# A change to a kernel

A Trainium2 kernel in raw Bass. Each change is traced through the code before it is run; then its result is given, and at the end why.

## The inputs

The reference program's inputs, by name, type and shape:

~~~text
L0_attn_a_x: float32 [16, 256, 128]
L0_attn_a_Wq: float32 [128, 128]
L0_attn_a_bq: float32 [128]
L0_attn_a_Wk: float32 [128, 128]
L0_attn_a_bk: float32 [128]
L0_attn_a_Wv: float32 [128, 128]
L0_attn_a_bv: float32 [128]
L0_attn_b_w_tor: float32 [128, 128]
L0_attn_b_b_tor: float32 [128]
L0_attn_b_in_proj_w: float32 [384, 128]
L0_attn_b_in_proj_b: float32 [384]
L0_attn_b_out_w: float32 [128, 128]
L0_attn_b_out_b: float32 [128]
L0_ffn_Wr: float32 [128, 8]
L0_ffn_Wg: float32 [8, 128, 512]
L0_ffn_Wu: float32 [8, 128, 512]
L0_ffn_Wd: float32 [8, 512, 128]
~~~

## The kernel

This version passes the check below. Parts that the changes do not touch are left out, as marked.

~~~python
from contextlib import ExitStack
import numpy as np
import concourse.bass as bass
from concourse import mybir
F32 = mybir.dt.float32
F32R = mybir.dt.float32r
BF16 = mybir.dt.bfloat16
I32 = mybir.dt.int32
U32 = mybir.dt.uint32
ALU = mybir.AluOpType
ACT = mybir.ActivationFunctionType
X = mybir.AxisListType.X
P = 128
ROWS, POSITIONS, D = 16, 256, 128
TOKENS = ROWS * POSITIONS
TILES = TOKENS // P
HEADS, HD = 16, 8
SCALE = 1.0 / float(np.sqrt(np.float32(HD)))
EPS = 1e-5
BATCH = 4
TB = BATCH * P
QUADS = TILES // BATCH
PAIRS = TILES // 2
EXPERTS, HIDDEN, TOPK = 8, 512, 2
CHUNKS = HIDDEN // P
DEPTH_SCALE = float(1.0 / np.sqrt(12))
REGION = TOKENS + P
STEPS = 71
# ... lines 29 to 36 stand in the diff
    p = np.arange(P)
    c[:, C_IDENT:C_UPPER] = np.eye(P)
    c[:, C_UPPER:C_BIAS] = p[:, None] < p[None, :]
    key = np.arange(32)
    same = (p[:, None] // 16) % 2 == key[None, :] // 16
    turn = (key[None, :] % 16 - p[:, None] % 16) % 16
    near = (turn == 0).astype(np.float32) + (turn == 1) + (turn == 15)
    c[:, C_BIAS:C_EYE] = np.where(same, near, np.float32(-1e30))
    c[:, C_EYE:C_EXPERT] = p[:, None] % 32 == key[None, :]
    c[:, C_EXPERT:C_BASE] = np.arange(EXPERTS)
# ... lines 47 to 55 stand in the diff
        self.sem, self.per = sem, per
    def start(self, eng):
        eng.sem_inc(self.sem, 2 * self.per)
    def wait(self, eng, n, part=None):
        eng.wait_ge(self.sem, n * self.per + (2 * self.per + (self.per if part is None else part)))
    def before(self, eng, n, back):
        eng.wait_ge(self.sem, n * self.per + (3 - back) * self.per)
def settle(k, eng):
    eng.sem_inc(k.idle, 1)
def emptied(eng, sem, n, s, per):
    if s >= 2:
        eng.wait_ge(sem, (n - s % 2) * (per // 2))
# ... lines 68 to 78 left out
def allocate(nc, ctx):
    k = Kernel()
    k.nc = nc
    def sb(name, shape, dt=F32):
        return ctx.enter_context(nc.sbuf_tensor(name, shape, dt))
    k.idle = ctx.enter_context(nc.semaphore("idle"))
    k.used = []
    k.clearing = set()
    def sem(name):
        num = next(n for n in nc.free_semaphores if n not in k.clearing)
        k.used.append(nc.alloc_semaphore(name, num=num))
        return k.used[-1]
    k.sem = sem
    k.wide = [ctx.enter_context(nc.psum_tensor(f"wide{i}", [P, 1024], F32)) for i in range(4)]
    k.bank = [k.wide[i // 2][:, i % 2 * 512:(i % 2 + 1) * 512] for i in range(8)]
    k.stream = sb("stream", [P, TILES, ROW])
    k.const = sb("const", [P, C_END])
    k.ident = k.const[:, C_IDENT:C_UPPER]
    k.upper = sb("upper", [P, P], BF16)
# ... lines 98 to 104 stand in the diff
    k.region = sb("region", [P, EXPERTS], BF16)
    k.wv = [sb("wv_a", [P, D]), sb("wv_b", [P, D])]
    k.wout = sb("wout", [P, D])
    k.wr = sb("wr", [P, EXPERTS])
    k.cols = sb("cols", [P, 4])
    k.rows = sb("rows", [P, D])
# ... lines 111 to 115 left out
def setup(k, d):
    nc = k.nc
    weighed, loaded, staged, folded, bias_there, bias_spread, bias_folded, cleared, evened, summed, parted = (
        k.sem(f"setup_{x}") for x in (
# ... lines 120 to 122 left out
    with ExitStack() as ctx:
        sb = lambda name, shape: ctx.enter_context(nc.sbuf_tensor(f"setup_{name}", shape, F32))
        raw = sb("raw", [P, 6, D])
        cols = sb("cols", [P, 6])
# ... lines 127 to 131 left out
        part = ctx.enter_context(nc.sbuf_tensor("setup_part", [P, 3, D], BF16))
        rest = sb("rest", [P, 2, D])
        spare = sb("spare", [P, SPARE, ROW])
        block = ctx.enter_context(nc.Block(no_gpsimd_drain=True))
# ... lines 136 to 141 left out
        def _(sp):
            for dst, src in first:
                sp.dma_start(dst, src).then_inc(weighed, 16)
            for dst, src in fixed:
                sp.dma_start(dst, src).then_inc(loaded, 16)
            sp.wait_ge(staged, 2)
            for j in range(SPARE):
                sp.dma_start(d.routed[EXPERTS * REGION + j * P:EXPERTS * REGION + (j + 1) * P, :],
                             spare[:, j, :]).then_inc(cleared, 16)
            sp.wait_ge(loaded, 16 * len(fixed))
            sp.wait_ge(cleared, 16 * SPARE)
        @block.tensor
        def _(pe):
            pe.wait_ge(weighed, 16 * len(first))
            nc.tensor.matmul(psF[:, 0:3 * D], raw[:, TORUS, :], raw[:, Q:V + 1, :], start=True, stop=True)
            for j, w in enumerate((Q, K, V)):
                last = nc.tensor.matmul(psB[:, j:j + 1], raw[:, w, :], cols[:, TORUS:TORUS + 1], start=True, stop=True)
            last.then_inc(folded, 1)
            pe.wait_ge(evened, 1)
            nc.tensor.matmul(psE[:, 0:EXPERTS], even[:, :], wr[:, :], start=True, stop=True).then_inc(summed, 1)
            pe.wait_ge(bias_spread, 1)
            nc.tensor.matmul(psB[:, P:2 * P], spread[:, :], k.wout[:, :], start=True, stop=True).then_inc(bias_folded, 1)
        @block.vector
        def _(dve):
# ... lines 166 to 171 left out
                last = nc.vector.memset(empty[:, :, D + 2:ROW], 0.0)
            last.then_inc(staged, 1)
            nc.vector.memset(k.offset[:, :], 0.0)
            dve.wait_ge(weighed, 16 * len(first))
# ... lines 176 to 187 stand in the diff
            nc.vector.tensor_tensor(bias[:, :], psB[:, 2:3], cols[:, V:V + 1], ALU.add).then_inc(bias_there, 1)
            nc.vector.tensor_tensor(k.cols[:, 3:4], psB[:, 1:2], cols[:, K:K + 1], ALU.add).then_inc(bias_there, 1)
# ... lines 190 to 196 stand in the diff
                                  psF[:, 2 * D:3 * D].rearrange("p (i g e) -> p g i e", g=4, e=HD))
            dve.wait_ge(summed, 1)
            nc.vector.tensor_tensor(k.wr[:, :], wr[:, :], psE[:, 0:EXPERTS], ALU.subtract)
            dve.wait_ge(bias_folded, 1)
            nc.vector.tensor_tensor(row[:, :], row[:, :], psB[:, P:2 * P], ALU.add).then_inc(parted, 1)
# ... lines 202 to 214 left out
def crossed(ap, n, tiles):
    return ap.rearrange("(s b m t) c -> m b s (t c)", s=ROWS, b=8, t=tiles)[bass.ds(n, 1)].rearrange("m b s x -> (m b) s x")
def make_table(k, dve, r, ps):
    nc = k.nc
    links = [0]
    def then(ins):
        ins.then_inc(r.table_sem, 1)
        links[0] += 1
        dve.wait_ge(r.table_sem, links[0])
    dve.wait_ge(r.totals, 1)
    then(nc.vector.tensor_copy(r.count_i[:, :], ps[:, 0:EXPERTS]))
    then(nc.vector.tensor_scalar(r.tiles_i[:, :], r.count_i[:, :], P - 1, None, ALU.add))
    then(nc.vector.tensor_scalar(r.tiles_i[:, :], r.tiles_i[:, :], 7, None, ALU.arith_shift_right))
    then(nc.vector.tensor_copy(r.tiles_f[:, :], r.tiles_i[:, :]))
    nc.vector.tensor_scalar(r.jump[:, :], r.tiles_f[:, :], -float(P), float(REGION), ALU.mult, ALU.add)
    then(nc.vector.tensor_tensor_scan(r.upto[:, :], r.tiles_f[:, :], k.tails[:, 0, 0:EXPERTS], 0.0, ALU.add, ALU.add))
    steps = k.const[:, C_STEP:C_ROOT]
    wide = [P, STEPS, EXPERTS]
# ... lines 233 to 238 stand in the diff
    nc.vector.tensor_copy(k.table[:, 0:STEPS, 0], r.row_f[0:1, :])
    nc.vector.memset(r.capped, 0.0)
    then(nc.vector.memset(k.table[:, STEPS:, 0], 0))
    then(nc.vector.tensor_scalar(r.capped[:, BEHIND:BEHIND + STEPS], k.step_expert[0:1, :], float(EXPERTS - 1), None, ALU.min))
    nc.vector.scalar_tensor_tensor(k.table[:, :, 1], r.capped[:, 0:STEPS + BEHIND], float(EXPERTS),
                                   r.capped[:, BEHIND:STEPS + 2 * BEHIND], ALU.mult, ALU.add)
def counted(k, tag, *names):
    return [k.sem(f"{tag}_{x}") for x in names]
def first_layer(k, d):
    nc = k.nc
    tag = "la"
    BLK = 64
# ... lines 251 to 253 left out
    scored, peaked, shifted, flat, risen, mixed, mixed_copied, flipped, inverted, divided, based, summed = counted(
# ... lines 255 to 257 left out
     seen_there, ranked, spotted, placed) = counted(
        k, tag, "stat2", "moments2", "rooted2", "part_rooted2", "normed2", "turned2", "copied2", "logits", "taken", "topped",
        "indexed", "hot", "picked", "seen", "ranked", "spotted", "placed")
    (staged0, staged1, staged2, staged3, weights_high, weights_low, wd_loaded, sent, kept, tails, totals, table_sem, gap, gap_scaled, risen2, cleared,
     o_cleared, weighed) = counted(
# ... lines 263 to 266 left out
    psP, psO, psX = k.bank[4:6], k.bank[6], k.bank[7]
    EARLY = {-4: (0,), -2: (1,), -1: (2, 3), 1: (4, 5), 2: (6, 7)}
    with ExitStack() as ctx:
        sb = lambda name, shape, dt=F32: ctx.enter_context(nc.sbuf_tensor(f"{tag}_{name}", shape, dt))
        two = lambda name, shape, dt=F32: [sb(f"{name}{u}", shape, dt) for u in range(2)]
        each = lambda name, shape: [sb(f"{name}{c}", shape) for c in range(QUADS)]
        stats, mom, root_in, rstd, nmr = (each(x, s) for x, s in (
# ... lines 274 to 276 left out
        norm = sb("norm", [P, BATCH, D])
# ... lines 278 to 284 left out
        side = sb("side", [P, TB])
# ... lines 286 to 290 left out
        hot = two("hot", [P, BATCH, TOPK, EXPERTS])
        both = two("both", [P, BATCH + 1, EXPERTS], BF16)
        spot = sb("spot", [P, BATCH, TOPK, EXPERTS])
        place = sb("place", [P, TILES, TOPK], U32)
        less, rise, total = (two(x, [P, BATCH]) for x in ("less", "rise", "total"))
        stage = [sb(f"stage{u}", [P, HIDDEN]) for u in range(4)]
# ... lines 297 to 302 stand in the diff
        block = ctx.enter_context(nc.Block(no_gpsimd_drain=True))
        @block.sync
        def _(sp):
            def weight(s):
                if s >= 4:
                    sp.wait_ge(weights_low, s - 3)
                sp.dma_start(stage[s % 4][:, :], (d.wg, d.wu)[s % 2][s // 2, :, :]).then_inc(staged[s % 4], 16)
            def keep(c):
                sp.wait_ge(summed, 2 * c + 2)
                sp.dma_start(d.kept[c * TB:(c + 1) * TB, :].rearrange("(t p) c -> p t c", p=P),
                             k.stream[:, c * BATCH:(c + 1) * BATCH, 0:D]).then_inc(kept, 16)
            for s in range(4):
                weight(s)
            for p in range(2 * QUADS + 4):
                c = p // 2
                if 2 * p + 4 < 2 * EXPERTS:
                    weight(2 * p + 4)
                    weight(2 * p + 5)
                if p < EXPERTS:
                    sp.dma_start(k.wd[:, p, :, :], d.wd[p, :, :].rearrange("(j p) c -> p j c", p=P)).then_inc(wd_loaded, 16)
                if p % 2 and 0 <= c - 1 < QUADS:
                    keep(c - 1)
            sp.wait_ge(table_sem, 1)
            for e in range(0, EXPERTS, 2):
                end = sp.value_load(r.count_i[0:1, e:e + 1], min_val=0, max_val=TOKENS)
                sp.dma_start(d.routed[bass.ds(end + e * REGION, P), :], k.tails[:, e, :]).then_inc(tails, 16)
            sp.wait_ge(tails, 16 * EXPERTS)
            sp.wait_ge(kept, 16 * QUADS)
            sp.wait_ge(wd_loaded, 16 * EXPERTS)
        @block.gpsimd
        def _(pool):
            for u in range(2):
                last = nc.gpsimd.memset(stand[u][:, :, :, :, :], 0.0)
            last.then_inc(cleared, 1)
            pool.wait_ge(cleared, 1)
            def root1(c):
                pool.wait_ge(moments, c + 1)
                nc.gpsimd.tensor_scalar(root_in[c][:, 0, :], mom[c][:, :, 1], EPS, None, ALU.add)
                nc.gpsimd.tensor_scalar(root_in[c][:, 1, :], mom[c][:, :, 0], -1.0, None, ALU.mult).then_inc(part_rooted, 1)
# ... lines 342 to 345 left out
                nc.gpsimd.tensor_tensor(nmr[c][:, :], root_in[c][:, 1, :], rstd[c][:, :], ALU.mult).then_inc(rooted, 1)
            def root2(c):
                u = c % 2
                pool.wait_ge(moments2, c + 1)
                rows = k.stream[:, c * BATCH:(c + 1) * BATCH, :]
                nc.gpsimd.tensor_scalar(root_in2[u][:, 0, :], mom2[u][:, :, 1], EPS, None, ALU.add)
                nc.gpsimd.tensor_scalar(root_in2[u][:, 1, :], mom2[u][:, :, 0], -1.0, None, ALU.mult).then_inc(part_rooted2, 1)
# ... lines 353 to 356 left out
                nc.gpsimd.tensor_tensor(rows[:, :, D + 5], root_in2[u][:, 1, :], rows[:, :, D + 4], ALU.mult).then_inc(rooted2, 1)
            def bias_values(c):
                pool.wait_ge(normed, c + 1)
                tile = k.stream[:, c * BATCH:(c + 1) * BATCH, 0:D]
                nc.gpsimd.tensor_tensor(tile, tile, k.rows[:, :].unsqueeze(1).to_broadcast([P, BATCH, D]), ALU.add)\
                    .then_inc(based, 1)
# ... lines 363 to 367 left out
            def dispatch(t):
                if t % BATCH == 0:
                    pool.wait_ge(placed, t // BATCH + 1)
                for j in range(TOPK):
                    pool.indirect_dma_start(d.routed[:, :], bass.IndirectOffsetOnAxis(ap=place[:, t, j:j + 1], axis=0),
                                            k.stream[:, t, :], None).then_inc(sent, 16)
# ... lines 374 to 392 left out
            pool.wait_ge(sent, 16 * TOPK * TILES)
        @block.tensor
        def _(pe):
            pe.wait_ge(o_cleared, 1)
# ... lines 397 to 424 left out
            def turn_x2(c):
                pe.wait_ge(summed, 2 * c + 2)
# ... lines 427 to 543 left out
        def _(dve):
# ... lines 545 to 651 left out
            def weigh(c):
# ... lines 653 to 656 left out
                nc.vector.reciprocal(total[u][:, :], total[u][:, :]).then_inc(weighed, 1)
# ... lines 658 to 689 left out
        def _(act):
# ... lines 691 to 699 left out
            def out_xT(c):
# ... lines 701 to 703 left out
                nc.scalar.activation(xT[c % 2][:, :], psP[0], ACT.Copy).then_inc(copied, 1)
            def out_q(c):
# ... lines 706 to 708 left out
                nc.scalar.activation(qT[:, :], psX, ACT.Identity, bias=k.cols[:, 0:1]).then_inc(q_out, 1)
# ... lines 710 to 727 left out
            def out_x2T(c):
# ... lines 729 to 731 left out
                nc.scalar.activation(x2T[:, :], psP[0], ACT.Copy).then_inc(copied2, 1)
            def rise_up(p, gp, w):
# ... lines 734 to 736 left out
                nc.scalar.activation(probT[p % 2][gp][w][:, :], psP[w], ACT.Exp).then_inc(risen, 1)
            def out_side(p):
# ... lines 739 to 741 left out
                nc.scalar.activation(side[:, :], psO, ACT.Copy).then_inc(mixed_copied, 1)
# ... lines 743 to 748 left out
            act.wait_ge(cleared, 2)
# ... lines 750 to 779 left out
            for e in range(1, EXPERTS, 2):
                end = act.value_load(r.count_i[0:1, e:e + 1], min_val=0, max_val=TOKENS)
                act.dma_start(d.routed[bass.ds(end + e * REGION, P), :], k.tails[:, e, :]).then_inc(tails, 16)
def second_layer(k, d):
    nc = k.nc
    tag = "lb"
    BLK = 32
    (stat, moments, rooted, part_rooted, normed, turned, copied, q_ready, q_out, k_ready, k_out, v_ready, v_out) = counted(
        k, tag, "stat", "moments", "rooted", "part_rooted", "normed", "turned", "copied", "q_ready", "q_out", "k_ready",
        "k_out", "v_ready", "v_out")
# ... lines 790 to 810 stand in the diff
        stats2, mom2, root_in2 = (two(x, s) for x, s in (
            ("stats2", [P, BATCH, 6]), ("mom2", [P, BATCH, 2]), ("root_in2", [P, BATCH])))
        norm = sb("norm", [P, BATCH, D])
        xT, qT = two("xT", [P, TB]), sb("qT", [P, TB])
        x2T = sb("x2T", [P, TB])
        kz = two("kz", [P, 4, TB])
        stand = two("stand", [P, BATCH, 4, 4, 4 * (HD + 1)])
# ... lines 818 to 821 left out
        side = sb("side", [P, TB])
# ... lines 823 to 828 left out
        hot = two("hot", [P, BATCH, TOPK, EXPERTS])
        both = two("both", [P, BATCH + 1, EXPERTS], BF16)
        spot = sb("spot", [P, BATCH, TOPK, EXPERTS])
        place = sb("place", [P, TILES, TOPK], U32)
        less, rise, total = (two(x, [P, BATCH]) for x in ("less", "rise", "total"))
# ... lines 834 to 839 stand in the diff
        block = ctx.enter_context(nc.Block(no_gpsimd_drain=True))
        def probT(c, gp, w):
            if w == 0:
                return (probT00, probT10)[gp]
# ... lines 844 to 862 stand in the diff
            for u in range(2):
                last = nc.gpsimd.memset(stand[u][:, :, :, :, :], 0.0)
            last.then_inc(cleared, 1)
            pool.wait_ge(cleared, 1)
            def root1(c):
# ... lines 868 to 870 left out
                nc.gpsimd.tensor_scalar(root_in[u][:, 1, :], mom[u][:, :, 0], -1.0, None, ALU.mult).then_inc(part_rooted, 1)
# ... lines 872 to 877 left out
                nc.gpsimd.tensor_tensor(nmr[u][:, :], root_in[u][:, 1, :], rstd[u][:, :], ALU.mult).then_inc(rooted, 1)
            def root2(c):
                u = c % 2
                pool.wait_ge(moments2, c + 1)
                nc.gpsimd.tensor_tensor(k.stream[:, c * BATCH:(c + 1) * BATCH, D + 4], root_in2[u][:, :],
                                        k.const[:, C_ROOT:C_TOKEN].to_broadcast([P, BATCH]), ALU.pow).then_inc(rooted2, 1)
            def dispatch(t):
                c = t // BATCH
                if t % BATCH == 0:
                    pool.wait_ge(placed, c + 1)
# ... lines 888 to 892 left out
                for j in range(TOPK):
                    pool.indirect_dma_start(d.routed[:, :], bass.IndirectOffsetOnAxis(ap=place[:, t, j:j + 1], axis=0),
                                            k.stream[:, t, :], None).then_inc(sent, 16)
# ... lines 896 to 907 left out
            pool.wait_ge(sent, 16 * TOPK * TILES)
        @block.tensor
        def _(pe):
# ... lines 911 to 915 left out
            pe.wait_ge(o_cleared, 1)
# ... lines 917 to 945 left out
            def turn_x2(c):
                pe.wait_ge(summed, c + 1)
# ... lines 948 to 995 left out
            def turn(c, gp, w):
# ... lines 997 to 1007 left out
                elif w == 0:
                    if c >= 2:
                        pe.wait_ge(summed, c - 1)
# ... lines 1011 to 1042 left out
            def turn_back(c):
                pe.wait_ge(divided, 2 * c + 2)
                pe.wait_ge(risen, min(4 * (c + 2) + 1, 4 * QUADS))
                if c == QUADS - 1:
                    pe.wait_ge(summed, c)
                for t in range(BATCH):
                    last = nc.tensor.transpose(psP[0][:, t * P:(t + 1) * P], mix[c % 2][:, t, :], k.ident)
                last.then_inc(back, 1)
            def map_out(c):
                pe.wait_ge(back_copied, c + 1)
# ... lines 1053 to 1057 left out
                last.then_inc(mapped, 1)
# ... lines 1059 to 1103 left out
        @block.vector
        def _(dve):
            nc.vector.memset(psO, 0.0).then_inc(o_cleared, 1)
            nc.vector.memset(both[0][:, BATCH, :], 0.0)
            dve.wait_ge(cleared, 1)
            for u in range(2):
# ... lines 1110 to 1128 stand in the diff
                    dve.wait_ge(rooted, c - 1)
                for t in range(BATCH):
                    last = nc.vector.bn_aggr(mom[u][:, t, :], stats[u][:, t, :])
                last.then_inc(moments, 1)
            def measure2(c):
                u = c % 2
                dve.wait_ge(summed, c + 1)
# ... lines 1136 to 1145 left out
                nc.vector.tensor_scalar(root_in2[u][:, :], mom2[u][:, :, 1], EPS, None, ALU.add).then_inc(moments2, 1)
# ... lines 1147 to 1158 left out
            def divide(c, w):
# ... lines 1160 to 1163 left out
                nc.vector.reciprocal(inverse, out[:, :, :, HD]).then_inc(inverted, 1)
                dve.wait_ge(inverted, o + 1)
                if c >= 2:
                    dve.wait_ge(back, c - 1)
                nc.vector.tensor_tensor(mix[c % 2][:, 2 * w:2 * w + 2, :].rearrange("p t (i g e) -> p (t i) g e", g=4, e=HD),
                                        out[:, :, :, 0:HD], inverse.unsqueeze(3).to_broadcast([P, 8, 4, HD]), ALU.mult)\
                    .then_inc(divided, 1)
# ... lines 1171 to 1177 stand in the diff
                    .then_inc(taken, 1)
            def route(c):
                u = c % 2
                dve.wait_ge(taken, c + 1)
# ... lines 1182 to 1190 left out
                nc.vector.tensor_tensor(
                    hot[u][:, :, :, :], index[:, :, 0:TOPK].unsqueeze(3).to_broadcast([P, BATCH, TOPK, EXPERTS]),
                    number.unsqueeze(1).unsqueeze(1).to_broadcast([P, BATCH, TOPK, EXPERTS]), ALU.is_equal).then_inc(hot_there, 1)
# ... lines 1194 to 1197 left out
                nc.vector.tensor_tensor(both[u][:, 0:BATCH, :], hot[u][:, :, 0, :], hot[u][:, :, 1, :], ALU.add).then_inc(picked, 1)
# ... lines 1199 to 1206 left out
            def scale_gap(c):
# ... lines 1208 to 1213 left out
                nc.vector.tensor_tensor(less[u][:, :], less[u][:, :], rstd2, ALU.mult).then_inc(gap_scaled, 1)
            def spot_ranks(c):
# ... lines 1216 to 1218 left out
                nc.vector.tensor_tensor(spot[:, :, :, :], hot[u][:, :, :, :],
                                        rank.unsqueeze(2).to_broadcast([P, BATCH, TOPK, EXPERTS]), ALU.mult).then_inc(spotted, 1)
            def find_places(c):
# ... lines 1222 to 1226 left out
                with nc.allow_low_precision(reason="one term of each sum is not zero, a whole number"):
                    nc.vector.tensor_reduce(place[:, c * BATCH:(c + 1) * BATCH, :], spot[:, :, :, :], X, ALU.add)\
                        .then_inc(placed, 1)
            def weigh(c):
                u = c % 2
                dve.wait_ge(risen2, c + 1)
                nc.vector.tensor_scalar(total[u][:, :], rise[u][:, :], 1.0, None, ALU.add).then_inc(weighed, 1)
                dve.wait_ge(weighed, 3 * c + 1)
                nc.vector.reciprocal(total[u][:, :], total[u][:, :]).then_inc(weighed, 1)
# ... lines 1236 to 1238 left out
            for c in range(-5, QUADS + 4):
# ... lines 1240 to 1256 left out
                    measure1(c + 4)
                if 0 <= c - 2 < QUADS:
                    divide(c - 2, 1)
                if 0 <= c < QUADS:
# ... lines 1261 to 1268 stand in the diff
                    shift(c, 1)
                if 0 <= c - 3 < QUADS:
                    scale_gap(c - 3)
            make_table(k, dve, r, psX)
        @block.scalar
        def _(act):
            nc.scalar.activation(k.warm[:, 4:8], k.warm[:, 0:4], ACT.Exp)
            def normalise1(c):
                u = c % 2
                act.wait_ge(rooted, c + 1)
# ... lines 1279 to 1285 stand in the diff
                act.wait_ge(turned, c + 1)
                if c >= 2:
                    act.wait_ge(v_ready, c - 1)
                nc.scalar.activation(xT[c % 2][:, :], psP[0], ACT.Copy).then_inc(copied, 1)
            def out_q(c):
# ... lines 1291 to 1293 left out
                nc.scalar.activation(qT[:, :], psX, ACT.Identity, bias=k.cols[:, 2:3]).then_inc(q_out, 1)
# ... lines 1295 to 1302 left out
            def out_v(c):
# ... lines 1304 to 1306 left out
                for j in range(4):
                    rows = slice(BLK * j, BLK * (j + 1))
# ... lines 1309 to 1312 left out
            def out_x2T(c):
# ... lines 1314 to 1316 left out
                nc.scalar.activation(x2T[:, :], psP[1], ACT.Copy).then_inc(copied2, 1)
            def out_back(c):
                act.wait_ge(back, c + 1)
                if c >= 1:
                    act.wait_ge(mapped, c)
                nc.scalar.activation(mixT[:, :], psP[0], ACT.Copy).then_inc(back_copied, 1)
            def rise_up(c, gp, w):
# ... lines 1324 to 1328 left out
                nc.scalar.activation(probT(c, gp, w)[:, :], psP[w], ACT.Exp).then_inc(risen, 1)
            def out_side(c, w):
# ... lines 1331 to 1334 left out
                nc.scalar.activation(side[:, :], psO, ACT.Copy).then_inc(mixed_copied, 1)
# ... lines 1336 to 1338 left out
            act.wait_ge(cleared, 2)
# ... lines 1340 to 1366 left out
            act.wait_ge(table_sem, 1)
            for e in range(1, EXPERTS, 2):
                end = act.value_load(r.count_i[0:1, e:e + 1], min_val=0, max_val=TOKENS)
                act.dma_start(d.routed[bass.ds(end + e * REGION, P), :], k.tails[:, e, :]).then_inc(tails, 16)
# ... lines 1371 to 1376 stand in the diff
    loaded = [k.sem(f"moe_{tag}_loaded{u}") for u in range(4)]
    placed, weighed, normed = sem("placed"), sem("weighed"), sem("normed")
    stored = [k.sem(f"moe_{tag}_stored{u}") for u in range(2)]
    psG, psU = k.bank[0:2], k.bank[2:4]
    psH, psX, psY = k.bank[4], k.bank[5:7], k.bank[7]
    FIRST, PASSES = 4, (STEPS - 6) // 4
    with ExitStack() as ctx:
        sb = lambda name, shape, dt=F32: ctx.enter_context(nc.sbuf_tensor(f"moe_{tag}_{name}", shape, dt))
        rows = [sb(f"rows{u}", [P, ROW]) for u in range(4)]
        place = [sb(f"place{u}", [P, 1], U32) for u in range(4)]
        other = [sb(f"other{u}", [P, 1]) for u in range(4)]
# ... lines 1388 to 1394 left out
        block = ctx.enter_context(nc.Block(no_gpsimd_drain=True))
        @block.sync
        def _(sp):
            def step(n, s):
                row = sp.value_load(k.table[0:1, bass.ds(n, 1), 0:1].rearrange("p a c -> p (a c)"), min_val=0, max_val=REGION_ROWS - P)
                if s >= 4:
                    weighed.before(sp, n, 4)
                    settle(k, sp)
                u = s % 4
                sp.dma_start(rows[u][:, :], d.routed[bass.ds(row, P), :]).then_inc(loaded[u], 16)
            loop(sp, step, FIRST, 4, PASSES, STEPS)
        @block.gpsimd
        def _(pool):
# ... lines 1408 to 1416 stand in the diff
        @block.tensor
        def _(pe):
            for x in (turned, gated, upped, crossed, downed):
                x.start(pe)
            def turn(n, s):
# ... lines 1422 to 1424 left out
                nc.tensor.transpose(psX[u][:, 0:P], rows[s % 4][:, 0:D], k.ident).then_inc(turned.sem, 1)
            def experts_of(n):
                both = pe.value_load(k.table[0:1, bass.ds(n, 1), 1:2].rearrange("p a c -> p (a c)"),
                                     min_val=0, max_val=EXPERTS * EXPERTS - 1)
                return both % EXPERTS, both // EXPERTS
            def up(n, s, e):
# ... lines 1431 to 1433 left out
                for j, (ps, done) in enumerate(((psG, gated), (psU, upped))):
                    for i, (x, part) in enumerate(((hi, 0), (hi, 1), (lo, 0))):
                        last = nc.tensor.matmul(ps[u][:, :], x[u][:, :], w(j, part), start=i == 0, stop=i == 2)
                    last.then_inc(done.sem, 1)
            def cross(n, s):
# ... lines 1439 to 1443 left out
                last.then_inc(crossed.sem, 1)
            def down(n, s, e):
# ... lines 1446 to 1452 left out
                last.then_inc(downed.sem, 1)
# ... lines 1454 to 1473 left out
        def _(act):
            nc.scalar.activation(k.warm[:, 4:8], k.warm[:, 0:4], ACT.Silu)
            for x in (high, glowing, crossed_copied, normed):
                x.start(act)
            def normalise(n, s):
                row = rows[s % 4]
                act.wait_ge(loaded[s % 4], (n - s % 4) * 4 + 16)
                nc.scalar.activation(row[:, 0:D], row[:, 0:D], ACT.Identity, bias=row[:, D + 5:D + 6], scale=row[:, D + 4:D + 5])\
                    .then_inc(normed.sem, 1)
            def halve(n, s):
                u = s % 2
                turned.wait(act, n)
                nc.scalar.activation(hi[u][:, :], psX[u][:, 0:P], ACT.Copy).then_inc(high.sem, 1)
            normalise(0, 0)
            normalise(1, 1)
            halve(0, 0)
            halve(1, 1)
            normalise(2, 2)
            def step(n, s):
                if s < STEPS:
                    gated.wait(act, n)
                    nc.scalar.activation(glow[s % 2][:, :], psG[s % 2][:, :], ACT.Silu).then_inc(glowing.sem, 1)
                if s + 2 < STEPS:
                    halve(n + 2, s + 2)
                if s >= 1:
                    m, u = n - 1, (s - 1) % 2
                    crossed.wait(act, m)
                    nc.scalar.activation(hidT[u][:, :], psH[:, :], ACT.Copy).then_inc(crossed_copied.sem, 1)
                if s + 3 < STEPS:
                    normalise(n + 3, s + 3)
            loop(act, step, FIRST, 4, PASSES, STEPS + 1)
        @block.vector
        def _(dve):
            for x in (low, hidden, out_ready, placed, weighed):
                x.start(dve)
            def halve(n, s):
                u = s % 2
                high.wait(dve, n)
                nc.vector.tensor_tensor(lo[u][:, :], psX[u][:, 0:P], hi[u][:, :].bitcast(F32), ALU.subtract).then_inc(low.sem, 1)
            def find_places(n, s):
                v = s % 4
                turned.wait(dve, n)
                if s >= 4:
                    dve.wait_ge(stored[s % 2], (n - s % 2) * 8 - 16)
# ... lines 1518 to 1525 stand in the diff
                nc.vector.tensor_tensor(weight[v][:, :], other[v][:, :], rows[v][:, D + 2:D + 3], ALU.add).then_inc(weighed.sem, 1)
            def give(n, s):
                u = s % 2
                downed.wait(dve, n)
                emptied(dve, stored[u], n, s, 16)
                weighed.wait(dve, n)
                nc.vector.tensor_scalar(out[u][:, :], psY[:, 0:D], weight[s % 4][:, 0:1], None, ALU.mult).then_inc(out_ready.sem, 1)
            halve(0, 0)
            halve(1, 1)
            def step(n, s):
                u = s % 2
                if s < STEPS:
                    find_places(n, s)
                    upped.wait(dve, n)
                    glowing.wait(dve, n)
                    nc.vector.tensor_tensor(hid[u][:, :], psU[u][:, :], glow[u][:, :], ALU.mult).then_inc(hidden.sem, 1)
                    weigh(n, s)
                if s + 2 < STEPS:
                    halve(n + 2, s + 2)
# ... lines 1545 to 1588 stand in the diff
    k.used = []
# ... lines 1590 to 1596 stand in the diff
class Arrays:
    pass
_P = "L0_attn_a_", "L0_attn_b_", "L0_ffn_"
def kernel(**inputs):
# ... lines 1601 to 1623 left out
        arrays[f"in_{name}"] = v
        ap[name] = nc.dram_tensor(f"in_{name}", v.shape, _mybir.dt.from_np(v.dtype), kind="ExternalInput").ap()
    d.x, d.w_split, d.wout, d.wr, d.cols, d.rows = (ap[n] for n in ("x", "w_split", "wout", "wr", "cols", "rows"))
# ... lines 1627 to 1634 stand in the diff
    r = _run(nc, [arrays], core_ids=[0])
    return _np.asarray(r.results[0]["out"]).reshape(ROWS, POSITIONS, D)
~~~

## The check

Each version is built for the chip and then run in the instruction-level simulator with its race detector on. The run must end, and the outputs must be finite and agree with the reference within bounds. A version can fail by a data race, a semaphore race, a deadlock, NaN or inf, wrong values, a read of memory that it has not written, or a refusal by the build. The simulator fills memory that was never written with NaN and refuses most reads of bytes that still belong to an earlier tile. The race detector takes semaphore waits and drains, with what follows from them, as order. Queue order serves between TensorE's matmuls and transposes, except in the row-tile case below; on another engine it does not order a compute instruction's write after an earlier compute instruction's read, whatever the distance. It also counts as data races, when nothing orders them, two engines on one PSUM bank and 32-partition quadrant, reads included; two matmuls from different row tiles of one tiling mode into one bank and quadrant; and two Pool instructions in which different Q7 cores both read or both write the same 16 partitions, the cores being counted from each operand's start partition. A wait on an engine's compute instruction covers its earlier compute instructions. Most reads of SBUF or PSUM bytes last written under another tensor's name are refused, padding included.

## Change 1, to the kernel above

~~~diff
--- before.py
+++ after.py
@@ -29,8 +29,8 @@
 BEHIND = 3
 SPARE = STEPS - TOPK * TOKENS // P
 REGION_ROWS = EXPERTS * REGION + SPARE * P
-C_IDENT, C_UPPER, C_BIAS, C_EYE, C_EXPERT, C_BASE, C_STEP, C_ROOT, C_TOKEN, C_TAIL, C_HEAD, C_END = (int(x) for x in np.cumsum(
-    [0, P, P, 32, 32, EXPERTS, EXPERTS, STEPS, 1, TILES, EXPERTS + SPARE, 4]))
+C_IDENT, C_UPPER, C_BIAS, C_EYE, C_EXPERT, C_BASE, C_STEP, C_ROOT, C_TOKEN, C_OUT, C_TAIL, C_HEAD, C_AFTER, C_END = (int(x) for x in np.cumsum(
+    [0, P, P, 32, 32, EXPERTS, EXPERTS, STEPS, 1, TILES, TILES, EXPERTS + SPARE, 4, STEPS]))
 ROW = D + 6
 def constants():
     c = np.zeros((P, C_END), np.float32)
@@ -47,9 +47,11 @@
     c[:, C_BASE:C_STEP] = np.arange(EXPERTS) * REGION
     c[:, C_STEP:C_ROOT] = np.arange(STEPS)
     c[:, C_ROOT] = -0.5
-    c[:, C_TOKEN:C_TAIL] = 2 * (np.arange(TILES) * P + p[:, None])
-    c[:, C_TAIL:C_HEAD] = 2 * (TOKENS + np.arange(EXPERTS + SPARE) * P + p[:, None])
-    c[:, C_HEAD:C_END] = (p[:, None] % 32) // HD == np.arange(4)
+    c[:, C_TOKEN:C_OUT] = np.arange(TILES) * P + p[:, None]
+    c[:, C_OUT:C_TAIL] = p[:, None] % ROWS * POSITIONS + p[:, None] // ROWS * TILES + np.arange(TILES)
+    c[:, C_TAIL:C_HEAD] = TOKENS + np.arange(EXPERTS + SPARE) * P + p[:, None]
+    c[:, C_HEAD:C_AFTER] = (p[:, None] % 32) // HD == np.arange(4)
+    c[:, C_AFTER:C_END] = 16 * ((np.arange(STEPS) + 1) // 2 - 1)
     return c
 class Signal:
     def __init__(self, sem, per=1):
@@ -98,7 +100,7 @@
     k.ones = sb("ones", [P, P], BF16)
     k.tails = sb("tails", [P, EXPERTS, ROW])
     k.step_expert = sb("step_expert", [P, STEPS])
-    k.table = sb("table", [1, STEPS + BEHIND, 2], I32)
+    k.table = sb("table", [1, STEPS + BEHIND, 3], I32)
     k.wqk = [sb("wqk_a", [P, 2, D]), sb("wqk_b", [P, 2, D])]
     k.kbias = [sb("kbias_a", [P, 4]), sb("kbias_b", [P, 4])]
     k.eye, k.torus = sb("eye", [P, 32], BF16), sb("torus", [P, 32], BF16)
@@ -176,12 +178,12 @@
             nc.vector.tensor_copy(k.upper[:, :], k.const[:, C_UPPER:C_BIAS])
             nc.vector.tensor_copy(k.torus[:, :], k.const[:, C_BIAS:C_EYE])
             nc.vector.tensor_copy(k.eye[:, :], k.const[:, C_EYE:C_EXPERT])
-            nc.vector.tensor_copy(k.stream[:, :, D], k.const[:, C_TOKEN:C_TAIL])
+            nc.vector.tensor_copy(k.stream[:, :, D], k.const[:, C_TOKEN:C_OUT])
             nc.vector.tensor_copy(k.tails[:, :, D], k.const[:, C_TAIL:C_TAIL + EXPERTS])
             nc.vector.tensor_copy(spare[:, :, D], k.const[:, C_TAIL + EXPERTS:C_HEAD]).then_inc(staged, 1)
             nc.vector.tensor_scalar(k.wqk[0][:, 0, :], raw[:, 0, :], SCALE, None, ALU.mult)
             nc.vector.tensor_copy(k.wqk[0][:, 1, :], raw[:, 1, :])
-            nc.vector.tensor_scalar(k.kbias[0][:, :], k.const[:, C_HEAD:C_END], cols[:, 1:2], None, ALU.mult)
+            nc.vector.tensor_scalar(k.kbias[0][:, :], k.const[:, C_HEAD:C_AFTER], cols[:, 1:2], None, ALU.mult)
             nc.vector.tensor_scalar(k.region[:, :], k.const[:, C_BASE:C_STEP], 1.0 / P, None, ALU.mult)
             nc.vector.tensor_scalar(k.cols[:, 0:1], cols[:, 0:1], SCALE, None, ALU.mult)
             dve.wait_ge(folded, 1)
@@ -190,7 +192,7 @@
             nc.vector.tensor_scalar(k.cols[:, 2:3], psB[:, 0:1], cols[:, Q:Q + 1], SCALE, ALU.add, ALU.mult)
             dve.wait_ge(bias_there, 2)
             nc.vector.tensor_copy(spread[:, :], bias[:, :].to_broadcast([P, P])).then_inc(bias_spread, 1)
-            nc.vector.tensor_scalar(k.kbias[1][:, :], k.const[:, C_HEAD:C_END], k.cols[:, 3:4], None, ALU.mult)
+            nc.vector.tensor_scalar(k.kbias[1][:, :], k.const[:, C_HEAD:C_AFTER], k.cols[:, 3:4], None, ALU.mult)
             nc.vector.tensor_scalar(k.wqk[1][:, 0, :], psF[:, 0:D], SCALE, None, ALU.mult)
             nc.vector.tensor_copy(k.wqk[1][:, 1, :], psF[:, D:2 * D])
             nc.vector.tensor_copy(k.wv[1][:, :].rearrange("p (g i e) -> p g i e", g=4, e=HD),
@@ -233,6 +235,9 @@
     then(nc.vector.tensor_tensor(r.past[:, :, :], steps.unsqueeze(2).to_broadcast(wide),
                                  r.upto[:, :].unsqueeze(1).to_broadcast(wide), ALU.is_ge))
     then(nc.vector.tensor_reduce(k.step_expert[:, :], r.past[:, :, :], X, ALU.add))
+    nc.vector.memset(k.table[:, :, 2], 1)
+    then(nc.vector.tensor_tensor(r.other, k.step_expert[0:1, 1:STEPS], k.step_expert[0:1, 0:STEPS - 1], ALU.not_equal))
+    nc.vector.scalar_tensor_tensor(k.table[:, 1:STEPS, 2], r.other, 16.0, k.const[0:1, C_AFTER + 1:C_END], ALU.mult, ALU.add)
     then(nc.vector.tensor_tensor(r.past[:, :, :], r.past[:, :, :], r.jump[:, :].unsqueeze(1).to_broadcast(wide), ALU.mult))
     then(nc.vector.tensor_reduce(r.row_f[:, :], r.past[:, :, :], X, ALU.add))
     then(nc.vector.scalar_tensor_tensor(r.row_f[:, :], steps, float(P), r.row_f[:, :], ALU.mult, ALU.add))
@@ -297,6 +302,7 @@
         r = Kernel()
         r.totals, r.table_sem = totals, table_sem
         r.row_f, r.capped = side[:, 0:STEPS], side[0:1, TB // 2:TB // 2 + STEPS + 2 * BEHIND]
+        r.other = side[0:1, P:P + STEPS - 1]
         r.count_i, r.tiles_i = sb("count_i", [P, EXPERTS], I32), sb("tiles_i", [P, EXPERTS], I32)
         r.tiles_f, r.upto, r.jump = (sb(x, [P, EXPERTS]) for x in ("tiles_f", "upto", "jump"))
         r.past = prob[0][:, 0, 0:STEPS * EXPERTS].rearrange("p (s e) -> p s e", e=EXPERTS)
@@ -790,21 +796,19 @@
     scored, peaked, shifted, flat, risen, mixed, mixed_copied, flipped, inverted, divided = counted(
         k, tag, "scored", "peaked", "shifted", "flat", "risen", "mixed", "mixed_copied", "flipped",
         "inverted", "divided")
-    back, back_copied, mapped, summed, half_joined, joined, cleared, o_cleared = counted(
-        k, tag, "back", "back_copied", "mapped", "summed", "half_joined", "joined", "cleared", "o_cleared")
+    back, back_copied, mapped, summed, cleared, o_cleared, based = counted(
+        k, tag, "back", "back_copied", "mapped", "summed", "cleared", "o_cleared", "based")
     (stat2, moments2, rooted2, aggregated2, normed2, turned2, copied2, logits, taken, topped, indexed, hot_there, picked,
      seen_there, ranked, spotted, placed, gap, risen2, weighed) = counted(
         k, tag, "stat2", "moments2", "rooted2", "aggregated2", "normed2", "turned2", "copied2", "logits", "taken", "topped",
         "indexed", "hot", "picked", "seen", "ranked", "spotted", "placed", "gap", "risen2", "weighed")
     sent, tails, totals, table_sem, gap_scaled = counted(k, tag, "sent", "tails", "totals", "table", "gap_scaled")
-    kept_loaded = counted(k, tag, *(f"kept{c}" for c in range(QUADS)))
-    outs_loaded = counted(k, tag, "outs0", "outs1")
+    loaded = counted(k, tag, *(f"loaded{c}" for c in range(QUADS)))
     psS = k.wide[0:2]
     psP, psO, psX = k.bank[4:6], k.bank[6], k.bank[7]
     with ExitStack() as ctx:
         sb = lambda name, shape, dt=F32: ctx.enter_context(nc.sbuf_tensor(f"{tag}_{name}", shape, dt))
         two = lambda name, shape, dt=F32: [sb(f"{name}{u}", shape, dt) for u in range(2)]
-        outs = two("outs", [P, BATCH, TOPK * D])
         kept = sb("kept", [P, QUADS, BATCH, D])
         stats, mom, root_in, rstd, nmr = (two(x, s) for x, s in (
             ("stats", [P, BATCH, 6]), ("mom", [P, BATCH, 2]), ("root_in", [P, 2, BATCH]), ("rstd", [P, BATCH]), ("nmr", [P, BATCH])))
@@ -834,6 +838,7 @@
         r = Kernel()
         r.totals, r.table_sem = totals, table_sem
         r.row_f, r.capped = side[:, 0:STEPS], side[0:1, TB // 2:TB // 2 + STEPS + 2 * BEHIND]
+        r.other = side[0:1, P:P + STEPS - 1]
         r.count_i, r.tiles_i = sb("count_i", [P, EXPERTS], I32), sb("tiles_i", [P, EXPERTS], I32)
         r.tiles_f, r.upto, r.jump = (sb(x, [P, EXPERTS]) for x in ("tiles_f", "upto", "jump"))
         r.past = prob[:, 0, 0:STEPS * EXPERTS].rearrange("p (s e) -> p s e", e=EXPERTS)
@@ -844,19 +849,17 @@
             return probT11 if gp else probT01[c % 2]
         @block.sync
         def _(sp):
-            def fetch_outs(c):
-                if c >= 2:
-                    sp.wait_ge(joined, c - 1)
-                sp.dma_start(outs[c % 2][:, :, :].rearrange("p t c -> p (t c)"), crossed(d.outputs, c, BATCH))\
-                    .then_inc(outs_loaded[c % 2], 16)
             for c in range(QUADS):
-                sp.dma_start(kept[:, c, :, :].rearrange("p t c -> p (t c)"), crossed(d.kept, c, BATCH))\
-                    .then_inc(kept_loaded[c], 16)
-                fetch_outs(c)
+                sp.dma_start(kept[:, c, :, :].rearrange("p t c -> p (t c)"), crossed(d.kept, c, BATCH)).then_inc(loaded[c], 16)
+            for c in range(QUADS):
+                sp.wait_ge(summed, c + 1)
+                for t in range(BATCH):
+                    sp.dma_start(crossed(d.out, c, BATCH)[:, :, t * D:(t + 1) * D], k.stream[:, c * BATCH + t, 0:D]).then_inc(based, 16)
             sp.wait_ge(table_sem, 1)
             for e in range(0, EXPERTS, 2):
                 end = sp.value_load(r.count_i[0:1, e:e + 1], min_val=0, max_val=TOKENS)
                 sp.dma_start(d.routed[bass.ds(end + e * REGION, P), :], k.tails[:, e, :]).then_inc(tails, 16)
+            sp.wait_ge(based, 16 * TILES)
             sp.wait_ge(tails, 16 * EXPERTS)
         @block.gpsimd
         def _(pool):
@@ -1110,19 +1113,13 @@
                 for j in range(4):
                     last = nc.vector.memset(stand[u][BLK * j:BLK * (j + 1), :, :, :, j * (HD + 1) + HD], 1.0)
             last.then_inc(cleared, 1)
+            nc.vector.tensor_copy(k.stream[:, :, D], k.const[:, C_OUT:C_TAIL])
             number = k.const[:, C_EXPERT:C_BASE]
-            def join(c):
-                dve.wait_ge(kept_loaded[c], 16)
-                dve.wait_ge(outs_loaded[c % 2], 16 * (c // 2 + 1))
-                tile = k.stream[:, c * BATCH:(c + 1) * BATCH, 0:D]
-                nc.vector.tensor_tensor(tile, kept[:, c, :, :], outs[c % 2][:, :, 0:D], ALU.add).then_inc(half_joined, 1)
-                dve.wait_ge(half_joined, c + 1)
-                nc.vector.tensor_tensor(tile, tile, outs[c % 2][:, :, D:2 * D], ALU.add).then_inc(joined, 1)
             def measure1(c):
                 u = c % 2
-                dve.wait_ge(joined, c + 1)
-                for t in range(BATCH):
-                    last = nc.vector.bn_stats(stats[u][:, t, :], k.stream[:, c * BATCH + t, 0:D])
+                dve.wait_ge(loaded[c], 16)
+                for t in range(BATCH):
+                    last = nc.vector.bn_stats(stats[u][:, t, :], kept[:, c, t, :])
                 last.then_inc(stat, 1)
                 dve.wait_ge(stat, c + 1)
                 if c >= 2:
@@ -1171,7 +1168,7 @@
             def add_map(c):
                 dve.wait_ge(mapped, c + 1)
                 tile = k.stream[:, c * BATCH:(c + 1) * BATCH, 0:D]
-                nc.vector.tensor_tensor(tile, psP[0].rearrange("p (t c) -> p t c", c=D), tile, ALU.add).then_inc(summed, 1)
+                nc.vector.tensor_tensor(tile, psP[0].rearrange("p (t c) -> p t c", c=D), kept[:, c, :, :], ALU.add).then_inc(summed, 1)
             def take(c):
                 dve.wait_ge(logits, c + 1)
                 nc.vector.tensor_copy(logit[:, :, :], psP[1][:, 0:BATCH * EXPERTS].rearrange("p (t e) -> p t e", e=EXPERTS))\
@@ -1261,8 +1258,6 @@
                     peak(c, 1)
                 if 0 <= c - 3 < QUADS:
                     take(c - 3)
-                if 0 <= c + 5 < QUADS:
-                    join(c + 5)
                 if 0 <= c - 3 < QUADS:
                     route(c - 3)
                 if 0 <= c < QUADS:
@@ -1279,7 +1274,7 @@
                 if c >= 1:
                     act.wait_ge(turned, c)
                 for t in range(BATCH):
-                    last = nc.scalar.activation(norm[:, t, :], k.stream[:, c * BATCH + t, 0:D], ACT.Identity,
+                    last = nc.scalar.activation(norm[:, t, :], kept[:, c, t, :], ACT.Identity,
                                                 bias=nmr[u][:, t:t + 1], scale=rstd[u][:, t:t + 1])
                 last.then_inc(normed, 1)
             def out_xT(c):
@@ -1371,6 +1366,7 @@
 def experts(k, d, layer):
     nc = k.nc
     tag = "ab"[layer]
+    total = (d.kept, d.out)[layer]
     sem = lambda name, per=1: Signal(k.sem(f"moe_{tag}_{name}"), per)
     turned, high, low, gated, upped, glowing, hidden = (sem(x) for x in ("turned", "high", "low", "gated", "upped", "glowing", "hidden"))
     crossed, crossed_copied, downed, out_ready = sem("crossed"), sem("crossed_copied"), sem("downed"), sem("out_ready")
@@ -1408,9 +1404,16 @@
             def step(n, s):
                 u = s % 2
                 out_ready.wait(pool, n)
+                if 1 <= s < 3:
+                    pool.wait_ge(stored[1 - u], 16)
+                elif s >= 3:
+                    after = pool.value_load(k.table[0:1, bass.ds(n, 1), 2:3].rearrange("p a c -> p (a c)"),
+                                            min_val=16, max_val=16 * STEPS)
+                    pool.wait_ge(stored[1 - u], after)
                 settle(k, pool)
-                pool.indirect_dma_start(d.expert[:, :], bass.IndirectOffsetOnAxis(ap=place[s % 4][:, 0:1], axis=0),
-                                        out[u][:, :], None, bounds_check=2*TOKENS-1, oob_is_err=False).then_inc(stored[u], 16)
+                pool.indirect_dma_start(total[:, :], bass.IndirectOffsetOnAxis(ap=place[s % 4][:, 0:1], axis=0),
+                                        out[u][:, :], None, bounds_check=TOKENS - 1, oob_is_err=False,
+                                        compute_op=ALU.add).then_inc(stored[u], 16)
             loop(pool, step, FIRST, 4, PASSES, STEPS)
             for u in range(2):
                 pool.wait_ge(stored[u], 16 * ((STEPS + 1 - u) // 2))
@@ -1518,8 +1521,7 @@
                 settle(k, dve)
                 nc.vector.scalar_tensor_tensor(other[v][:, :], rows[v][:, D + 1:D + 2], k.step_expert[:, bass.ds(n, 1)],
                                                rows[v][:, D + 3:D + 4], ALU.not_equal, ALU.mult)
-                nc.vector.scalar_tensor_tensor(place[v][:, :], rows[v][:, D + 1:D + 2], k.step_expert[:, bass.ds(n, 1)],
-                                               rows[v][:, D:D + 1], ALU.not_equal, ALU.add).then_inc(placed.sem, 1)
+                nc.vector.tensor_copy(place[v][:, :], rows[v][:, D:D + 1]).then_inc(placed.sem, 1)
             def weigh(n, s):
                 v = s % 4
                 placed.wait(dve, n)
@@ -1545,44 +1547,6 @@
                 if s >= 2:
                     give(n - 2, s - 2)
             loop(dve, step, FIRST, 4, PASSES, STEPS + 2)
-def combine(k, d):
-    nc = k.nc
-    half_joined, joined = k.sem("join_half"), k.sem("join_joined")
-    loaded = [k.sem(f"join_loaded{n}") for n in range(QUADS)]
-    stored = k.sem("join_stored")
-    with ExitStack() as ctx:
-        outs = [ctx.enter_context(nc.sbuf_tensor(f"join_outs{n}", [P, BATCH, TOPK * D], F32)) for n in range(QUADS)]
-        sums = ctx.enter_context(nc.sbuf_tensor("join_sums", [P, QUADS, BATCH, D], F32))
-        block = ctx.enter_context(nc.Block(no_gpsimd_drain=True))
-        def fetch(eng, n):
-            eng.dma_start(outs[n][:, :, :], d.outputs[n * TB:(n + 1) * TB, :].rearrange("(t p) c -> p t c", p=P))\
-                .then_inc(loaded[n], 16)
-        def give(eng, n):
-            eng.wait_ge(joined, n + 1)
-            eng.dma_start(crossed(d.out, n, BATCH), sums[:, n, :, :].rearrange("p t c -> p (t c)"))\
-                .then_inc(stored, 16)
-        @block.sync
-        def _(sp):
-            for n in range(0, QUADS, 2):
-                fetch(sp, n)
-            for n in range(0, QUADS, 2):
-                give(sp, n)
-            sp.wait_ge(stored, 16 * QUADS)
-        @block.scalar
-        def _(act):
-            for n in range(1, QUADS, 2):
-                fetch(act, n)
-            for n in range(1, QUADS, 2):
-                give(act, n)
-            act.wait_ge(stored, 16 * QUADS)
-        @block.vector
-        def _(dve):
-            for n in range(QUADS):
-                dve.wait_ge(loaded[n], 16)
-                nc.vector.tensor_tensor(sums[:, n, :, :], k.stream[:, n * BATCH:(n + 1) * BATCH, 0:D], outs[n][:, :, 0:D], ALU.add)\
-                    .then_inc(half_joined, 1)
-                dve.wait_ge(half_joined, n + 1)
-                nc.vector.tensor_tensor(sums[:, n, :, :], sums[:, n, :, :], outs[n][:, :, D:2 * D], ALU.add).then_inc(joined, 1)
 def finish(k):
     k.nc.clear_and_free_semaphores(k.used)
     k.clearing = {s.num for s in k.used}
@@ -1590,7 +1554,7 @@
 def build(nc, d):
     with ExitStack() as ctx:
         k = allocate(nc, ctx)
-        stages = [(setup,), (first_layer,), (experts, 0), (second_layer,), (experts, 1), (combine,)]
+        stages = [(setup,), (first_layer,), (experts, 0), (second_layer,), (experts, 1)]
         for stage, *half in stages:
             stage(k, d, *half)
             finish(k)
@@ -1627,8 +1591,6 @@
     d.wv, d.wg, d.wu, d.wd, d.const = ap["wv"], ap["wg"], ap["wu"], ap["wd"], ap["const"]
     scratch = lambda name, shape, dt: nc.dram_tensor(name, shape, dt).ap()
     d.routed = scratch("routed", (REGION_ROWS, ROW), F32)
-    d.expert = scratch("expert_out", (2 * (TOKENS + (EXPERTS + SPARE) * P), D), F32)
-    d.outputs = d.expert[0:2 * TOKENS, :].rearrange("(t j) c -> t (j c)", j=TOPK)
     d.kept = scratch("kept", (TOKENS, D), F32)
     d.out = nc.dram_tensor("out", (TOKENS, D), _mybir.dt.float32, kind="ExternalOutput").ap()
     build(nc, d)
~~~

### Trace

**1. The hunks, in order.**
- Constants: C_OUT (32 columns) and C_AFTER (71) are added. Token and tail indices lose their factor 2.
- `k.table`: last axis goes from 2 to 3.
- Setup: the copy bounds for the stream index and `kbias` are renamed.
- `make_table`: fills table column 2 through `r.other`, which is `side[0:1, 128:198]` in both layers.
- Second layer: `outs`, `join`, `half_joined`, `joined` and the `outs`/`kept` semaphores go. `loaded[c]` and `based` come. `kept` feeds `measure1`, `normalise1` and `add_map`. SP stores the stream into `d.out`. DVE rewrites `k.stream[:, :, D]`.
- `experts`: Pool waits on the other `stored` semaphore, then scatters with `compute_op=ALU.add` into `d.kept` or `d.out`. `place` becomes a copy.
- `combine`, `d.expert` and `d.outputs` are removed.

**2. Constant layout.** There are fourteen names and fourteen list entries. SPARE = 71 - 64 = 7. TOKEN to OUT is 32 wide, OUT to TAIL 32, TAIL to HEAD 15, HEAD to AFTER 4, AFTER to END 71. The copies use `C_TOKEN:C_OUT` (32) and `C_HEAD:C_AFTER` (4), which match their destinations. The load of `k.const` is in a left-out line; its array and tile both follow C_END.

**3. Do the indices name the right rows?** First layer: `keep` stores tile 4c+t, partition p at row (4c+t)*128+p, and C_TOKEN is tile*128+p. Equal. Second layer: `crossed` splits 4096 rows as s=16, b=8, m=8, t=4 and puts b, s on the partitions, so p = 16b+s and the row is s*256 + b*32 + 4m + t. C_OUT is p%16*256 + p//16*32 + tile. For p=17, tile 5 both give 256+32+5 = 293. Tail and spare rows start at 4096, above `bounds_check=TOKENS - 1`, so they are dropped.

**4. Table column 2.** `then(tensor_reduce(k.step_expert...))` completes before `r.other` is computed. The memset to 1 and the `not_equal` precede one `then`, whose wait covers both, so the following `scalar_tensor_tensor` has its input and its write after the memset ordered. Its output is 70 elements, `r.other` is 70, and `C_AFTER + 1:C_END` is 70. All start on partition 0 and lie in SBUF. Values are small whole numbers, exact in fp32. The next `then` covers this write.

Does `r.other` hit a neighbour? `row_f` is columns 0 to 70, `capped` 256 to 332, `other` 128 to 197: disjoint. Could PE still read `side`? `make_table` begins with `dve.wait_ge(r.totals, 1)`, and `row_f` and `capped` rely on the same point. The PE increment itself is left out.

**5. Ordering of accumulates.** The Trainium skill's DMA page says an accumulate reads its destination and writes later, so overlapping accumulates lose data unless the earlier semaphore is awaited. Steps by hand:
- s=0: no wait.
- s=1: `stored[0]` >= 16, step 0 complete.
- s=2: `stored[1]` >= 16, step 1 complete; step 0 through `emptied`.
- s=3: base 16*(4//2-1) = 16, plus 16 on a new expert. `stored[0]` gets increments from steps 0 and 2, so 32 means step 2 has landed.
- s=36: base 16*(37//2-1) = 272. Steps 1, 3, ..., 35 give 18 increments, 288, which is 272+16.
- s=70: base 544, with 16 gives 560 = 35*16, the odd steps 1 to 69. `max_val` 1136 and `min_val` 16 hold.

Without a change of expert, only step s-1 may still be in flight. `give(s)` calls `emptied(dve, stored[u], n, s, 16)`, for s=36 a wait for 288 on `stored[0]`: steps 0 to 34. `out_ready.wait(pool, n)` carries that to Pool. Step s-3 was awaited likewise by `give(s-1)`. So s-2 and everything older is complete.

**6. May s and s-1 of the same expert overlap?** Rows of one expert's region are distinct tokens, since `hot` picks two different experts per token; the remainder rows are out of range. Real destination rows are therefore disjoint, and within one DMA each index appears once, which the same page requires for accumulate. Across experts the 16 extra in the table forces completion. Spare steps carry only dropped rows. The earlier scatter into `d.expert` also left s and s-1 unordered; whether an accumulate's footprint is taken row by row by the detector is not printed.

**7. Is the Pool wait a semaphore race?** For the lower value, 16k on `stored[1-u]`, steps to s-3 must supply it. Step s-1 increments the same semaphore, but its `give` waited for s-3's full count before the DMA could be issued. The value 16k is thus reached before s-1 contributes, and no partial mixing meets it. The upper value needs all of s-1. The semaphore is awaited after issue of s-1 on Pool, so there is no cycle: `stored` depends only on DMAs already issued. `settle` stays after the waits.

**8. Pool operands.** The value load reads `k.table[0:1, ds(n,1), 2:3]`, written in an earlier block under that name. Accumulate is allowed on the GpSimd-issued path, and fp32 to fp32 needs no cast. `total` covers 4096 rows of 128.

**9. `place` and its reuse.** `tensor_copy` from `rows[:, D:D+1]` to U32 still increments `placed.sem`. For s >= 4 the `stored` wait is (s - s%2)*8 - 16: s=4 gives 16, step 0 done, the last user of slot 0. `weigh` still has `other`.

**10. Second layer's inputs.** SP loads all eight `kept` slices, each with its own `loaded[c]`. `measure1` waits 16 there. `normalise1` on ACT waits `rooted`, which follows `moments` from DVE, hence the load. `add_map` is on DVE after the same wait. Nothing overwrites `kept`. The stream's columns 0 to 127 are first written by `add_map`, before `summed`. The printed consumers wait on `summed`, except `dispatch`, which waits on `placed`, a later DVE increment.

**11. The base stores.** SP waits `summed` >= c+1, then issues four DMAs, [8,16,128] in DRAM against [128,128] in SBUF, both in p = 16b+s order. Later stream writes printed are in column D+4, outside 0:D. Total 8*4*16 = 512 = `16 * TILES`, awaited only in full before the block ends. The accumulates into `d.out` come in the next stage. For `d.kept`, `sp.wait_ge(kept, 16 * QUADS)` does the same, and Pool's final `stored` waits precede the second layer's loads.

**12. Column D.** The DVE copy of C_OUT follows the first layer's `pool.wait_ge(sent, ...)`, so no old scatter reads it. New dispatches wait `placed`, a later DVE increment, which covers the copy.

**13. Removed waits and space.** The only printed `join` calls are in the loop, and they go. The first layer grows by 412 + 296 bytes per partition; its total cannot be formed from the printed lines. The second layer loses 16 KiB.

**14. Weighing.** No fault follows from the printed lines. The riskiest access is the accumulate of step s beside that of s-1. It is closed by `pool.wait_ge(stored[1 - u], after)` when the expert changes and by disjoint tokens when it does not, with `emptied` covering s-2. What remains is how the detector treats unordered accumulates on disjoint rows, and unseen space. The forecast is a pass.

Verdict before the run: it passes the check (chance of passing: 80 in 100).

### Result

The version passed the check. It also gave the right result on a Trainium2 chip.

## Why change 1 passed

A near version failed with a semaphore race:

~~~text
SemaphoreRace: Pool (I-3882) waits for semaphore $179 moe_a_stored0 >= 1, which can be met part-way through Pool (I-3870) (incremented it to 16): on hardware the wait may pass before all of it has landed.
~~~

From that version to this one:

~~~diff
--- before.py
+++ after.py
@@ -52,5 +52,5 @@
     c[:, C_TAIL:C_HEAD] = TOKENS + np.arange(EXPERTS + SPARE) * P + p[:, None]
     c[:, C_HEAD:C_AFTER] = (p[:, None] % 32) // HD == np.arange(4)
-    c[:, C_AFTER:C_END] = 16 * ((np.arange(STEPS) + 1) // 2)
+    c[:, C_AFTER:C_END] = 16 * ((np.arange(STEPS) + 1) // 2 - 1)
     return c
 class Signal:
@@ -238,6 +238,5 @@
     nc.vector.memset(k.table[:, :, 2], 1)
     then(nc.vector.tensor_tensor(r.other, k.step_expert[0:1, 1:STEPS], k.step_expert[0:1, 0:STEPS - 1], ALU.not_equal))
-    then(nc.vector.tensor_tensor(r.other, r.other, k.const[0:1, C_AFTER + 1:C_END], ALU.mult))
-    then(nc.vector.tensor_scalar(k.table[:, 1:STEPS, 2], r.other, 1.0, None, ALU.max))
+    nc.vector.scalar_tensor_tensor(k.table[:, 1:STEPS, 2], r.other, 16.0, k.const[0:1, C_AFTER + 1:C_END], ALU.mult, ALU.add)
     then(nc.vector.tensor_tensor(r.past[:, :, :], r.past[:, :, :], r.jump[:, :].unsqueeze(1).to_broadcast(wide), ALU.mult))
     then(nc.vector.tensor_reduce(r.row_f[:, :], r.past[:, :, :], X, ALU.add))
@@ -1406,7 +1405,9 @@
                 u = s % 2
                 out_ready.wait(pool, n)
-                if s >= 1:
+                if 1 <= s < 3:
+                    pool.wait_ge(stored[1 - u], 16)
+                elif s >= 3:
                     after = pool.value_load(k.table[0:1, bass.ds(n, 1), 2:3].rearrange("p a c -> p (a c)"),
-                                            min_val=1, max_val=16 * STEPS)
+                                            min_val=16, max_val=16 * STEPS)
                     pool.wait_ge(stored[1 - u], after)
                 settle(k, pool)
~~~

The place most easily broken is Pool's new wait before the accumulating scatter, because its value is read from a table. In the near version column 2 came from `tensor_scalar(..., 1.0, None, ALU.max)`. A step with no change of expert therefore got 1, and the guard was `if s >= 1` with `min_val=1`. The message names that value: `moe_a_stored0 >= 1`, met part-way through I-3870, which raises it to 16. The pair is likely steps 1 and 0.

The Trainium skill says that only the full 16 means a DMA's data has landed.

The passing version makes every value that a step waits for a multiple of 16 (the entries that keep the memset's 1, step 0 and those from `STEPS` on, are never waited for): `r.other, 16.0, k.const[0:1, C_AFTER + 1:C_END], ALU.mult, ALU.add` over `16 * ((np.arange(STEPS) + 1) // 2 - 1)`. Where that base would be 0 for an unchanged expert (steps 1 and 2), a fixed wait for 16 stands instead.

At step 36 the unchanged value is 272, 17 DMAs, odd steps 1 to 33. Step 35 also counts on that semaphore, but its `emptied` wait was (35 - 1) * 8 = 272, so 272 was complete before it was issued. With a new expert the value is 288, which needs step 35 whole. Unchanged experts may leave s and s-1 unordered; their real rows are distinct tokens.

The trace in hindsight. The forecast was right. Steps 5 and 7 decided it: the counts 16, 32, 272, 288, 544 and 560 recount correctly, and step 7 shows that the lower value is complete before step s-1 adds to the semaphore, which is the very condition the near version missed. Step 13 is false: "The second layer loses 16 KiB". Two `outs` of 4 * 256 fp32 are 2 * 4096 = 8192 bytes per partition, 8 KiB; the 412 and 296 added bytes are right. Step 4's order of the last `side` reads before `totals` rested on left-out lines, and step 2's load of `k.const` too. The pass settles step 6's doubt for the detector, unordered accumulates of s and s-1 on disjoint rows being accepted, and step 13's doubt about space.

To carry over. When a wait on a DMA semaphore takes its value from a table, check that every entry that a wait reads, the "no need to wait" one included, is a multiple of 16, and that the next DMA on that semaphore, beyond that count, is ordered after the count is fully reached or after the wait itself.
